# A change to a kernel

A Trainium2 kernel in Tile for eight cores. Each change is traced through the code before it is run; then its result is given, and at the end why.

## The inputs

From the reference program:

~~~python
kernel_name = 'mk_recurrent_d1_jaxref_r4_187eda'
~~~

The reference program's inputs, by name, type and shape, before any split over the cores:

~~~text
L0_attn_x: bfloat16 [2, 2048, 512]
L0_attn_norm_w: bfloat16 [512]
L0_attn_norm_b: bfloat16 [512]
L0_attn_x_proj_w: bfloat16 [256, 512]
L0_attn_dt_proj_w: bfloat16 [512, 128]
L0_attn_dt_proj_b: bfloat16 [512]
L0_attn_A_log: bfloat16 [512, 64]
L0_attn_D_param: bfloat16 [512]
L0_attn_out_proj_w: bfloat16 [512, 512]
L0_ffn_wa: bfloat16 [512, 16]
L0_ffn_rg: bfloat16 [16, 512, 256]
L0_ffn_rgb: bfloat16 [16, 256]
L0_ffn_rw1: bfloat16 [16, 512, 256]
L0_ffn_rb1: bfloat16 [16, 256]
L0_ffn_rw2: bfloat16 [16, 256, 512]
L0_ffn_rb2: bfloat16 [16, 512]
L0_ffn_sg: bfloat16 [2, 512, 256]
L0_ffn_sgb: bfloat16 [2, 256]
L0_ffn_sw1: bfloat16 [2, 512, 256]
L0_ffn_sb1: bfloat16 [2, 256]
L0_ffn_sw2: bfloat16 [2, 256, 512]
L0_ffn_sb2: bfloat16 [2, 512]
~~~

## The kernel

This version passes the check below. Parts that the changes do not touch are left out, as marked.

~~~python
from concourse import mybir
import concourse.bass as bass
from concourse.masks import make_identity
from concourse.kernels.custom_comms.mesh import tile_mesh_allgather_device, tile_mesh_alltoall_device
F32 = mybir.dt.float32
BF = mybir.dt.bfloat16
AF = mybir.ActivationFunctionType
ALU = mybir.AluOpType
RG = [list(range(8))]
EPS = 1e-5
NT = 16
NR = 4
ND = 5
E_R, E_S = 16, 2
def input_shard_spec():
    own = ("core_b", "hbm")
    return {
        "L0_attn_dt_proj_w": (own, None),
        "L0_attn_dt_proj_b": (own,),
        "L0_attn_A_log": (own, None),
    }
def kernel(tc, ins, outs):
    nc = tc.nc
    V, A, G, T, S = nc.vector, nc.scalar, nc.gpsimd, nc.tensor, nc.sync
# ... lines 25 to 31 left out
    with tc.sbuf_pool(name="const", bufs=1) as cp, \
         tc.sbuf_pool(name="work", bufs=2) as wp, \
         tc.tile_pool(name="dram", bufs=1, space=bass.MemoryType.DRAM) as dp, \
# ... lines 35 to 37 left out
        def mtile(shape, dtype=F32):
            return psM.tile(shape, dtype, tag="m", name="m")
        A.preload_act_table_set("natural_log_exp_and_others")
        ident = cp.tile([128, 128], BF, name="ident")
        make_identity(nc, ident[:])
        ones = cp.tile([1, 128], BF, name="ones")
        V.memset(ones[:], 1.0)
        al = wp.tile([128, 64], BF, name="al", bufs=1)
# ... lines 46 to 49 left out
        ae = wp.tile([128, 64], BF, name="ae", bufs=1)
        A.activation(ae[:], al[:], AF.Exp)
        hm = wp.tile([128, 2], F32, name="hm", bufs=1)
        V.tensor_reduce(hm[:], ident[:].rearrange("p (s h c) -> p h s c", s=4, h=2), axis=mybir.AxisListType.XY, op=ALU.add)
        Ast = cp.tile([128, 128], BF, name="Ast")
        for h in range(2):
            V.tensor_scalar(Ast[:, 64 * h:64 * h + 64], ae[:], hm[:, h:h + 1], -1.0, op0=ALU.mult, op1=ALU.mult)
        selq = cp.tile([64, 2, 128], BF, name="selq")
# ... lines 58 to 60 left out
        onec = cp.tile([64, 1], BF, name="onec")
        V.memset(onec[:], 1.0)
        nw = cp.tile([128, 4], BF, name="nw")
        nb = cp.tile([128, 4], BF, name="nb")
        dpar = cp.tile([128, 4], BF, name="dpar")
        for t_, k_ in ((nw, "attn_norm_w"), (nb, "attn_norm_b"), (dpar, "attn_D_param")):
            S.dma_start(out=t_[:], in_=g[k_].rearrange("(k p) -> p k", p=128))
        nwf = cp.tile([128, 4], F32, name="nwf")
        V.tensor_copy(nwf[:], nw[:])
        dparf = cp.tile([128, 4], F32, name="dparf")
        V.tensor_copy(dparf[:], dpar[:])
        wown = cp.tile([128, 128], BF, name="wown")
        bown = cp.tile([128, 128], BF, name="bown")
        wob = wp.tile([128, 2, 128], BF, name="wob", bufs=1)
        dtb = cp.tile([1, 128], BF, name="dtb")
        S.dma_start(out=wob[:, 0, :], in_=g["attn_norm_w"][bass.ds(qoff, 128)].partition_broadcast(128))
        S.dma_start(out=wob[:, 1, :], in_=g["attn_norm_b"][bass.ds(qoff, 128)].partition_broadcast(128))
        def perm(t2):
            return t2.rearrange("p (h s c) -> p s h c", h=2, s=4)
        for t_, k_ in ((wown, 0), (bown, 1)):
            V.tensor_copy(t_[:].rearrange("p (s h c) -> p s h c", s=4, h=2), perm(wob[:, k_, :]))
        S.dma_start(out=dtb[:], in_=g["attn_dt_proj_b"].unsqueeze(0))
        xpw = wp.tile([128, 2, 512], BF, name="xpw", tag="big", bufs=1)
        S.dma_start(out=xpw[:], in_=g["attn_x_proj_w"].rearrange("(a p) d -> p a d", p=128))
        wdr = cp.tile([128, 4, 128], BF, name="wdr")
        wB = cp.tile([128, 4, 64], BF, name="wB")
        wCd = cp.tile([128, 4, 2, 64], BF, name="wCd")
        wBd = cp.tile([128, 4, 2, 64], BF, name="wBd")
        wraw = wp.tile([128, 4, 256], BF, name="wraw", tag="xsT", bufs=1)
# ... lines 90 to 102 left out
        bdr = cp.tile([128, 1], F32, name="bdr")
        V.tensor_copy(bdr[:], psb[:, 0:1])
        bBn = cp.tile([128, 1], F32, name="bBn")
        bCn = cp.tile([128, 1], F32, name="bCn")
        bBbc = cp.tile([1, 64], BF, name="bBbc")
        for j, (dst, lo) in enumerate(((bBn, 128), (bCn, 192))):
# ... lines 109 to 117 left out
        dtw = wp.tile([128, 128], BF, name="dtw", bufs=1)
        S.dma_start(out=dtw[:], in_=g["attn_dt_proj_w"])
        dtwT = cp.tile([128, 128], BF, name="dtwT")
        ps = mtile([128, 128], BF)
        T.transpose(ps[:], dtw[:], ident[:])
        V.tensor_copy(dtwT[:].rearrange("p (s h c) -> p s h c", s=4, h=2), perm(ps[:]))
        dtbp = cp.tile([1, 128], BF, name="dtbp")
        V.tensor_copy(dtbp[:].rearrange("p (s h c) -> p s h c", s=4, h=2), perm(dtb[:]))
        bdD = [dp.tile([2, 64 * 4160], BF, name=f"bdD{i}") for i in range(ND)]
        XD = [dp.tile([2, 8, 17408], BF, name=f"XD{i}") for i in range(ND)]
        bcD = [dp.tile([128, 64], BF, name=f"bcD{i}") for i in range(ND)]
        zt = wp.tile([128, 512], BF, name="zt", bufs=1)
        G.memset(zt[:], 0.0)
        def zero_fill(i):
            for e in range(2):
                S.dma_start(out=XD[i][e, :, 0:16384].rearrange("g (p f) -> p g f", p=32),
                            in_=zt[0:32].unsqueeze(1).to_broadcast([32, 8, 512]))
            for h in range(2):
                S.dma_start(out=bdD[i][h, 0:64 * 4096].rearrange("(p a f) -> p a f", p=64, a=8),
                            in_=zt[0:64].unsqueeze(1).to_broadcast([64, 8, 512]))
        NB = 6
        Cw = [[cp.tile([128, 64, 32], BF, name=f"Cw{i}_{o}") for o in range(2)] for i in range(1)]
        B2s = [cp.tile([128, 128], BF, name=f"B2s{i}") for i in range(NB)]
# ... lines 141 to 145 left out
        Hb = [cp.tile([128, 2 + 4096], BF, name=f"H{i}") for i in range(2)]
        p1 = cp.tile([128, 4096], BF, name="p1")
        for i in range(2):
            G.memset(Hb[i][:, 0:2], 0.0)
        carry0 = cp.tile([128, 2, 16], BF, name="carry0")
        V.memset(carry0[:], 0.0)
        def rstd(var, n, both, nm):
            v1 = wp.tile([128, n], F32, name=nm + "v1")
            V.tensor_scalar(v1[:], var, EPS, None, op0=ALU.add)
            if both:
                rv = wp.tile([128, n], F32, name=nm + "rv")
# ... lines 157 to 159 left out
            ln = wp.tile([128, n], F32, name=nm + "ln")
            A.activation(ln[:], v1[:], AF.Ln)
            r = wp.tile([128, n], F32, name=nm + "r")
# ... lines 163 to 165 left out
        def front(i0, n):
            W = n * 128
            xt = wp.tile([128, 2, 512], BF, name="xt")
            xo = wp.tile([128, 2, 128], BF, name="xo")
# ... lines 170 to 176 left out
            st = wp.tile([128, 4, 6], F32, name="st")
            mv = wp.tile([128, 4, 2], F32, name="mv")
# ... lines 179 to 185 left out
            xso = wp.tile([128, 2, 128], BF, name="xso")
# ... lines 187 to 192 left out
            xsT = wp.tile([128, 4, 256], BF, name="xsT", bufs=1)
# ... lines 194 to 202 left out
            drT = wp.tile([128, 256], BF, name="drT", bufs=1)
# ... lines 204 to 208 left out
            Cn = wp.tile([128, 256], BF, name="Cn", bufs=3)
# ... lines 210 to 214 left out
            Bn = wp.tile([128, 2, 64], BF, name="Bn", bufs=3)
            A.activation(Bn[:, 0:n, :], ps[:, 0:W].rearrange("p (n o t) -> p n o t", n=n, o=2)[:, :, 0, :], AF.Identity, bias=bBn[:, 0:1])
            yield
            bcp = wp.tile([64, 2, 64], BF, name="bcp", bufs=1)
# ... lines 219 to 222 left out
            qs = wp.tile([64, 2], F32, name="qs", bufs=4)
# ... lines 224 to 229 left out
            rz = wp.tile([128, 2, 128], F32, name="rz", bufs=1)
            A.activation(rz[:, 0:n, :], psz[:, 0:n, :], AF.Relu)
            nz = wp.tile([128, 2, 128], F32, name="nz", bufs=1)
# ... lines 233 to 237 left out
            dt = wp.tile([128, 2, 128], BF, name="dt", bufs=1)
            V.tensor_tensor(dt[:, 0:n, :], rz[:, 0:n, :], nz[:, 0:n, :], op=ALU.add)
            dtx = wp.tile([128, 2, 128], BF, name="dtx", bufs=4)
            V.tensor_tensor(dtx[:, 0:n, :], dt[:, 0:n, :], xso[:, 0:n, :], op=ALU.mult)
            yield
            for j in range(n):
# ... lines 244 to 249 left out
                dtD = wp.tile([128, 2, 64], BF, name="dtD", bufs=3)
                A.activation(dtD[:].rearrange("p o t -> p (o t)"), psd[:], AF.Copy)
                for e in range(2):
                    S.dma_start(out=XD[i % ND][e].rearrange("g (c w) -> g c w", c=16)[:, :, 0:64],
                                in_=dtD[:, e, :])
                yield
                psd = mtile([128, 64], BF)
                T.transpose(psd[:], dtx[0:64, j, :], ident[0:64, 0:64])
                dx1 = wp.tile([128, 64], BF, name="dx1")
                A.activation(dx1[:], psd[:], AF.Copy)
                S.dma_start(out=bcD[i % ND][:], in_=dx1[:])
                yield
                psq = mtile([128, 64])
                for h in range(2):
                    for k in range(4):
                        T.matmul(psq[64 * h:64 * h + 64, :], xsT[:, k, j * 128 + 64:j * 128 + 128], wB[:, k, :], start=(k == 0), stop=False)
                    T.matmul(psq[64 * h:64 * h + 64, :], ones[:, 0:64], bBbc[:], start=False, stop=True)
                B2 = B2s[i % NB]
                for h in range(2):
                    A.activation(B2[64 * h:64 * h + 64, 64 * h:64 * h + 64], psq[64 * h:64 * h + 64, :], AF.Copy)
                fr[i] = (qs, Bn, Cn, j, B2, dtx)
                yield
        ysb_t = {}
        bd_t = {}
        cout_t = {}
        hst = {}
        def fl(t4):
            return t4[:].rearrange("p G c t -> p (G c) t")
        def mine(k):
            return fr[k // 2], 16 * (k % 2)
        def load(i):
            X = wp.tile([128, 2, 1024], BF, name="X", bufs=2)
            for e in range(2):
                S.dma_start(out=X[:, e, :], in_=XD[i % ND][e, :, 0:16384].rearrange("g (c f) -> g c f", c=16))
            bd = wp.tile([128, 64, 64], BF, name="bd", bufs=2)
            for h in range(2):
                S.dma_start(out=bd[64 * h:64 * h + 64].rearrange("p t c -> p (t c)"), in_=bdD[i % ND][h, 0:64 * 4096].rearrange("(p f) -> p f", p=64))
            bd_t[i] = bd, X
        def pre_u1(k):
            i, gh = k // 2, k % 2
            qs, Bn, Cn, j, B2, dtx = fr[i]
            bc = wp.tile([128, 2, 16, 64], BF, name="bc")
            for h in range(2):
                for Gi in range(2):
                    r0 = 64 * Gi + 32 * gh + 16 * h
                    S.dma_start(out=bc[64 * h:64 * h + 64, Gi].rearrange("p c t -> p (c t)"),
                                in_=bcD[i % ND][r0:r0 + 16, :].rearrange("c t -> (c t)").partition_broadcast(64))
            u1 = wp.tile([128, 2, 16, 64], BF, name="u1", bufs=2)
            G.tensor_tensor(fl(u1), fl(bc), Bn[:, j, :].unsqueeze(1).to_broadcast([128, 32, 64]), op=ALU.mult)
            hst.setdefault(k, {})["u1"] = u1
        def expo(k, e, jb):
            i, gh = k // 2, k % 2
            if jb == 0:
                hst.setdefault(k, {})[e] = wp.tile([128, 2, 16, 64], BF, name=f"E{e}", bufs=(1, 1, 2)[e])
            Eo = hst[k][e]
            pa = psA.tile([128, 2, 512], F32, name="pa")
            X = bd_t[i][1]
            xs_ = ((0,), (1,), (0, 1))[e]
            for n_, o in enumerate(xs_):
                for Gi in range(2):
                    r0 = 64 * Gi + 32 * gh
                    T.matmul(pa[:, Gi, :], Ast[r0:r0 + 32, :], X[r0:r0 + 32, o, jb * 512:(jb + 1) * 512],
                             start=(n_ == 0), stop=(n_ == len(xs_) - 1), tile_position=(r0, 0))
            A.activation(Eo[:, :, jb * 8:jb * 8 + 8, :].rearrange("p G c t -> p G (c t)"), pa[:], AF.Exp)
        def mcorr(k):
            d = hst[k]
            m = wp.tile([128, 2, 16, 64], BF, name="mm", bufs=1)
            V.tensor_tensor(fl(m), fl(d[1]), fl(d["u1"]), op=ALU.mult)
            corr = wp.tile([128, 2, 16], BF, name="corr")
            d["cin"] = cout_t.pop(k - 2) if k >= 2 else carry0
            V.tensor_tensor(corr[:], d[2][:, :, :, 0], d["cin"][:], op=ALU.mult)
            G.memset(d[2][:, :, :, 0], 0.0)
            d["m"], d["corr"] = m, corr
        def pvm(k, b8):
            d = hst[k]
            i, gh = k // 2, k % 2
            Gi, jb = b8 // 2, b8 % 2
            js = slice(jb * 8, jb * 8 + 8)
            cb = Gi * 32 + gh * 16 + jb * 8
            pv = psV.tile([128, 8, 64], F32, name="pv")
            T.matmul(pv[:], fr[i][4][:], bd_t[i][0][:, :, cb:cb + 8].rearrange("p t c -> p c t"), start=True, stop=False)
            T.matmul(pv[:].rearrange("p c t -> p (c t)"), ident[:], d["m"][:, Gi, js, :].rearrange("p c t -> p (c t)"), start=False, stop=False)
            T.matmul(pv[:, :, 0], ident[:], d["corr"][:, Gi, js], start=False, stop=True)
            d["pv", b8] = pv
        def scan(k, b8):
            d = hst[k]
            Gi, jb = b8 // 2, b8 % 2
            o0 = 1 + (k % 2) * 2048 + b8 * 512
            V.tensor_tensor_scan(Hb[k // 2 % 2][:, o0:o0 + 512],
                                 d[2][:, Gi, jb * 8:jb * 8 + 8, :].rearrange("p c t -> p (c t)"),
                                 d.pop(("pv", b8))[:].rearrange("p c t -> p (c t)"), initial=0.0, op0=ALU.mult, op1=ALU.add)
        def p1f(k):
            d = hst[k]
            H = Hb[k // 2 % 2]
            o0 = (k % 2) * 2048
            pk = p1[:, o0:o0 + 2048]
            V.tensor_tensor(pk, d[0][:].rearrange("p G c t -> p (G c t)"), H[:, o0:o0 + 2048], op=ALU.mult)
            V.tensor_tensor(pk.rearrange("p (G c t) -> p G c t", G=2, c=16)[:, :, :, 0], d[0][:, :, :, 0], d["cin"][:], op=ALU.mult)
            cout = wp.tile([128, 2, 16], BF, name="cout", bufs=4)
            G.tensor_copy(cout[:], H[:, 1 + o0:2049 + o0].rearrange("p (G c t) -> p G c t", G=2, c=16)[:, :, :, 63])
            cout_t[k] = cout
            hst.pop(k)
        def ccopy(i):
            qs, Bn, Cn, j, B2, dtx = fr[i]
            for o in range(2):
                for h in range(2):
                    dst = Cw[0][o][64 * h:64 * h + 64].rearrange("p (a t) m -> p a (t m)", a=4)[:, :, h:h + 15 * 34 + 1:34]
                    A.activation(dst, Cn[64 * h:64 * h + 64, j * 128 + 64 * o:j * 128 + 64 * o + 64].rearrange("p (a b) -> p a b", a=4), AF.Copy)
        def contract(i):
            qs, Bn, Cn, j, B2, dtx = fr[i]
            rd = i // 4
            if i % 4 == 0:
                ysb_t[rd] = wp.tile([128, 8, 64], BF, name="ysb", bufs=3)
            Sq = wp.tile([64, 2, 128], BF, name="Sq")
            V.tensor_scalar(Sq[:], selq[:], qs[:, j:j + 1], None, op0=ALU.mult)
            py = mtile([128, 2, 64])
            def at(base, t):
                return base.rearrange("p (gh G c t) -> p G gh c t", gh=2, G=2, c=16)[:, :, :, :, t]
            for o, src in ((1, Hb[i % 2][:, 1:4097]), (0, p1[:])):
                if o == 0:
                    for h in range(2):
                        T.matmul(py[:, 0, :], Sq[:, h, :], dtx[0:64, j, :].rearrange("p (s h c) -> p h s c", s=4, h=2)[:, h],
                                 start=(h == 0), stop=False, skip_group_check=True)
                for b in range(16):
                    for a in range(4):
# ... lines 375 to 380 left out
        LAST = 2 * NT - 1
        def cycle(k):
            if k % 2 and k >= 1 and (k + 3) // 2 < NT:
                load((k + 3) // 2)
# ... lines 385 to 417 left out
        xown = cp.tile([128, 4, 512], BF, name="xown")
        xn1 = cp.tile([128, 4, 512], BF, name="xn1")
        xn1T = cp.tile([128, 4, 512], BF, name="xn1T")
        gt = cp.tile([128, 4, 512], BF, name="gt")
        def ffn():
            for rd in range(NR):
                for bb in range(2):
                    S.dma_start(out=xown[64 * bb:64 * bb + 64, rd, :],
                                in_=xf[bass.DynSlice(bb * 2048 + rd * 512 + (pid // 2) * 128 + pid % 2, 64, 2), :])
            st = wp.tile([128, 4, 6], F32, name="st")
            mv = wp.tile([128, 4, 2], F32, name="mv")
            for j in range(4):
                V.bn_stats(st[:, j, :], xown[:, j, :])
                V.bn_aggr(mv[:, j, :], st[:, j, :])
            r = rstd(mv[:, :, 1], 4, False, "o")
            for j in range(4):
                V.tensor_scalar(xn1[:, j, :], xown[:, j, :], mv[:, j, 0:1], r[:, j:j + 1], op0=ALU.subtract, op1=ALU.mult)
                ps = mtile([128, 4, 128], BF)
                for k in range(4):
                    T.transpose(ps[:, k, :], xn1[:, j, k * 128:(k + 1) * 128], ident[:])
                V.tensor_copy(xn1T[:, :, j * 128:(j + 1) * 128], ps[:])
                yield
            wa = wp.tile([128, 4, 16], BF, name="wa", bufs=1)
            S.dma_start(out=wa[:], in_=g["ffn_wa"].rearrange("(k p) e -> p k e", p=128))
            psl = mtile([128, 4, 16])
            for j in range(4):
                for k in range(4):
                    T.matmul(psl[:, j, :], xn1T[:, k, j * 128:(j + 1) * 128], wa[:, k, :], start=(k == 0), stop=(k == 3))
            aff = wp.tile([128, 4, 16], F32, name="aff", bufs=1)
            A.activation(aff[:], psl[:], AF.Exp, scale=-1.0)
            V.tensor_scalar(aff[:], aff[:], 1.0, None, op0=ALU.add)
            V.reciprocal(aff[:], aff[:])
            yield
            iot = wp.tile([128, 16], F32, name="iot", bufs=1)
            G.iota(iot[:], pattern=[[1, 16]], base=0, channel_multiplier=0, allow_small_or_imprecise_dtypes=True)
            comb = wp.tile([128, 4, 18], BF, name="comb", bufs=1)
            V.memset(comb[:], 1.0)
            for j in range(4):
                m8 = wp.tile([128, 8], F32, name="m8")
                V.max(m8[:], aff[:, j, :])
                ssum = wp.tile([128, 1], F32, name="ssum")
                V.tensor_tensor(ssum[:], m8[:, 0:1], m8[:, 1:2], op=ALU.add)
                V.reciprocal(ssum[:], ssum[:])
                i8 = wp.tile([128, 8], mybir.dt.uint32, name="i8")
                V.max_index(i8[:], m8[:], aff[:, j, :])
                i8f = wp.tile([128, 2], F32, name="i8f")
                V.tensor_copy(i8f[:], i8[:, 0:2])
                oh = wp.tile([128, 16], F32, name="oh")
                V.tensor_scalar(oh[:], iot[:], i8f[:, 0:1], None, op0=ALU.is_equal)
                V.scalar_tensor_tensor(oh[:], iot[:], i8f[:, 1:2], oh[:], op0=ALU.is_equal, op1=ALU.add)
                V.scalar_tensor_tensor(comb[:, j, 0:16], oh[:], ssum[:, 0:1], aff[:, j, :], op0=ALU.mult, op1=ALU.mult)
                yield
            combT = cp.tile([18, 512], BF, name="combT")
            for j in range(4):
                ps = mtile([18, 128], BF)
                T.transpose(ps[:], comb[:, j, :], ident[:])
                V.tensor_copy(combT[:, j * 128:(j + 1) * 128], ps[:])
            cD = dp.tile([18, 512], BF, name="cD")
            S.dma_start(out=cD[:], in_=combT[:])
            gbt = cp.tile([128, 18, 2], F32, name="gbt")
            b1t = cp.tile([128, 18, 2], F32, name="b1t")
            gbr = wp.tile([36, 128], BF, name="gbr", bufs=1)
            b1r = wp.tile([36, 128], BF, name="b1r", bufs=1)
            for t_, dst, rn, sn in ((gbr, gbt, "ffn_rgb", "ffn_sgb"), (b1r, b1t, "ffn_rb1", "ffn_sb1")):
                S.dma_start(out=t_[0:32, :], in_=g[rn].rearrange("e (a f) -> (e a) f", a=2))
                S.dma_start(out=t_[32:36, :], in_=g[sn].rearrange("e (a f) -> (e a) f", a=2))
                ps = mtile([128, 36], BF)
                T.transpose(ps[:], t_[:], ident[0:36, 0:36])
                V.tensor_copy(dst[:].rearrange("p e a -> p (e a)"), ps[:])
            b2 = cp.tile([18, 512], BF, name="b2")
            S.dma_start(out=b2[0:16, :], in_=g["ffn_rb2"])
            S.dma_start(out=b2[16:18, :], in_=g["ffn_sb2"])
            acc = cp.tile([128, 4, 512], F32, name="acc")
            for j in range(4):
                po = mtile([128, 512])
                T.matmul(po[:], combT[:, j * 128:(j + 1) * 128], b2[:], start=True, stop=False)
                T.matmul(po[:], ident[:], xn1[:, j, :], start=False, stop=True)
                V.tensor_copy(acc[:, j, :], po[:])
                yield
            ffs.update(gbt=gbt, b1t=b1t, acc=acc, cD=cD)
        ffs = {}
        def ffn_phase(es):
            gbt, b1t, acc, cD = ffs["gbt"], ffs["b1t"], ffs["acc"], ffs["cD"]
            ne = len(es)
            yh = wp.tile([128, 2, 3, 2, 512], BF, name="yh", tag="big", bufs=1)
            yall, h1all = yh[:, 0], yh[:, 1]
            w2all = wp.tile([128, 3, 2, 512], BF, name="w2all", bufs=1)
            cbc = wp.tile([128, 3, 512], BF, name="cbc", bufs=1)
            nr = len([e for e in es if e < 16])
            S.dma_start(out=cbc[:, 0:nr, :].rearrange("p e t -> p (e t)"), in_=cD[es[0]:es[0] + nr, :].rearrange("e t -> (e t)").partition_broadcast(128))
            for n_, e in enumerate(es):
                rg, r1, r2, ee = (g["ffn_rg"], g["ffn_rw1"], g["ffn_rw2"], e) if e < 16 else (g["ffn_sg"], g["ffn_sw1"], g["ffn_sw2"], e - 16)
                wg = wp.tile([128, 4, 256], BF, name="wg")
                w1 = wp.tile([128, 4, 256], BF, name="w1")
                S.dma_start(out=wg[:], in_=rg[ee].rearrange("(k p) f -> p k f", p=128))
                S.dma_start(out=w1[:], in_=r1[ee].rearrange("(k p) f -> p k f", p=128))
                S.dma_start(out=w2all[:, n_], in_=r2[ee].rearrange("(a p) d -> p a d", p=128))
                for w_, b_, d_ in ((wg, gbt, yall), (w1, b1t, h1all)):
                    for a in range(2):
                        pg = mtile([128, 512])
                        for k in range(4):
                            T.matmul(pg[:], w_[:, k, a * 128:(a + 1) * 128], xn1T[:, k, :], start=(k == 0), stop=(k == 3))
                        A.activation(d_[:, n_, a, :], pg[:], AF.Identity, bias=b_[:, e, a:a + 1])
                        yield
            yf = yall[:, 0:ne].rearrange("p e a t -> p (e a t)")
            gi_ = A.activation(yf, yf, AF.Gelu)
            A.preload_act_table_set("natural_log_exp_and_others")
            yield
            V.tensor_tensor(yf, yf, h1all[:, 0:ne].rearrange("p e a t -> p (e a t)"), op=ALU.mult)
            for n_ in range(nr):
                for a in range(2):
                    G.tensor_tensor(yall[:, n_, a, :], yall[:, n_, a, :], cbc[:, n_, :], op=ALU.mult)
            yield
            for j in range(4):
                po = mtile([128, 512])
                for n_ in range(ne):
                    for a in range(2):
                        T.matmul(po[:], yall[:, n_, a, j * 128:(j + 1) * 128], w2all[:, n_, a, :], start=(n_ == 0 and a == 0), stop=(n_ == ne - 1 and a == 1))
                V.tensor_tensor(acc[:, j, :], acc[:, j, :], po[:], op=ALU.add)
                yield
        def ffn_gate():
            acc = ffs["acc"]
            for j in range(4):
                ex = wp.tile([128, 512], F32, name="ex", bufs=1)
                A.activation(ex[:], acc[:, j, :], AF.Exp, scale=-1.0)
                V.tensor_scalar(ex[:], ex[:], 1.0, None, op0=ALU.add)
                V.reciprocal(ex[:], ex[:])
                V.tensor_tensor(gt[:, j, :], acc[:, j, :], ex[:], op=ALU.mult)
                yield
        WoTp = cp.tile([128, 4, 512], BF, name="WoTp")
        WoTD = cp.tile([128, 4, 512], BF, name="WoTD")
        def prep_out():
            wo = wp.tile([128, 4, 512], BF, name="wo", tag="big", bufs=1)
            S.dma_start(out=wo[:], in_=g["attn_out_proj_w"].rearrange("(a p) d -> p a d", p=128))
            for k in range(4):
                ps = mtile([128, 4, 128], BF)
                for a in range(4):
                    T.transpose(ps[:, a, :], wo[:, a, k * 128:(k + 1) * 128], ident[:])
                V.tensor_scalar(WoTD[:, k, :], ps[:].rearrange("p a o -> p (a o)"), dparf[:, k:k + 1], None, op0=ALU.mult)
                yield
            for qp in range(2):
                for h in range(2):
                    ps = mtile([128, 4, 128], BF)
                    for a in range(4):
                        for q2 in range(2):
                            d0 = (2 * qp + q2) * 128 + h * 64
                            T.transpose(ps[64 * q2:64 * q2 + 64, a, :], wo[:, a, d0:d0 + 64], ident[:])
                    V.tensor_copy(WoTp[:, qp * 2 + h, :], ps[:].rearrange("p a o -> p (a o)"))
                    yield
        def finish(rd):
            ys = ysb_t.pop(rd)
            yr = wp.tile([128, 8, 64], BF, name="yr")
            tile_mesh_alltoall_device(tc, yr[:], ys[:], replica_groups=RG)
            for _ in range(8):
                yield
            yT = wp.tile([128, 4, 128], BF, name="yT")
            ps = mtile([128, 4, 128], BF)
            for rp in range(4):
                T.transpose(ps[:, rp, :], yr[:, 2 * rp:2 * rp + 2, :].rearrange("p r c -> p (r c)"), ident[:])
            V.tensor_copy(yT[:], ps[:])
            yield
            po = mtile([128, 512])
            for k in range(4):
                T.matmul(po[:], xn1T[:, k, rd * 128:(rd + 1) * 128], WoTD[:, k, :], start=(k == 0), stop=False, skip_group_check=True)
            for bb in range(2):
                for qp in range(2):
                    for h in range(2):
                        lhs = yT[:, bb * 2 + qp, :].rearrange("p (t h) -> p h t", h=2)[:, h, :]
                        T.matmul(po[64 * bb:64 * bb + 64, :], lhs, WoTp[:, qp * 2 + h, :], start=False, stop=(qp == 1 and h == 1), skip_group_check=True)
            yield
            sg = wp.tile([128, 512], F32, name="sg", bufs=1)
            V.tensor_tensor(sg[:], po[:], gt[:, rd, :], op=ALU.mult)
            res = wp.tile([128, 512], BF, name="res")
            V.tensor_tensor(res[:], sg[:], xown[:, rd, :], op=ALU.add)
            allr = wp.tile([128, 8, 512], BF, name="allr", tag="big", bufs=1)
            tile_mesh_allgather_device(tc, allr[:], res[:], "R p f -> S p R f", replica_groups=RG)
# ... lines 594 to 596 left out
        def back():
            yield from ffn()
            yield from prep_out()
            for k in range(6):
                yield from ffn_phase(list(range(3 * k, 3 * k + 3)))
            yield from ffn_gate()
            for rd in range(NR):
                while done[0] < 8 * rd + 8:
                    yield
                yield from finish(rd)
        def fronts():
            for i0 in range(2, NT, 2):
                if i0 < ND:
                    for i in range(i0, min(i0 + 2, ND)):
                        zero_fill(i)
                yield from front(i0, 2)
                while done[0] < 2 * i0 - 4:
                    yield
        done = [-1]
        fq, bq = fronts(), back()
        def slot():
            next(fq, None)
            next(bq, None)
        def need(i):
            while i < NT and i not in fr:
                next(fq)
        f0 = front(0, 1)
        next(f0)
        zero_fill(0)
        for _ in f0:
# ... lines 627 to 630 left out
        for _ in f1:
# ... lines 632 to 654 left out
~~~

## The check

Each version is built for the chip and then run in the instruction-level simulator with its race detector on. The run must end, and the outputs must be finite and agree with the reference within bounds. A version can fail by a data race, a semaphore race, a deadlock, NaN or inf, wrong values, a read of memory that it has not written, or a refusal by the build. The simulator fills memory that was never written with NaN and refuses most reads of bytes that still belong to an earlier tile. Tile gives a tile its slot at its first write; tiles of one tag take their slots in the order in which the code first writes them, while other ready work may be reordered; a deadlock over slots is found when the kernel is built.

## Change 1, to the kernel above

~~~diff
--- before.py
+++ after.py
@@ -271,7 +271,6 @@
                 yield
         ysb_t = {}
         bd_t = {}
-        cout_t = {}
         hst = {}
         def fl(t4):
             return t4[:].rearrange("p G c t -> p (G c) t")
@@ -316,9 +315,13 @@
             m = wp.tile([128, 2, 16, 64], BF, name="mm", bufs=1)
             V.tensor_tensor(fl(m), fl(d[1]), fl(d["u1"]), op=ALU.mult)
             corr = wp.tile([128, 2, 16], BF, name="corr")
-            d["cin"] = cout_t.pop(k - 2) if k >= 2 else carry0
-            V.tensor_tensor(corr[:], d[2][:, :, :, 0], d["cin"][:], op=ALU.mult)
-            G.memset(d[2][:, :, :, 0], 0.0)
+            if k >= 2:
+                o0 = 1 + (k % 2) * 2048
+                d["cin"] = Hb[(k // 2 - 1) % 2][:, o0:o0 + 2048].rearrange("p (G c t) -> p G c t", G=2, c=16)[:, :, :, 63]
+            else:
+                d["cin"] = carry0[:]
+            V.tensor_tensor(corr[:], d[2][:, :, :, 0], d["cin"], op=ALU.mult)
+            V.memset(d[2][:, :, :, 0], 0.0)
             d["m"], d["corr"] = m, corr
         def pvm(k, b8):
             d = hst[k]
@@ -344,10 +347,7 @@
             o0 = (k % 2) * 2048
             pk = p1[:, o0:o0 + 2048]
             V.tensor_tensor(pk, d[0][:].rearrange("p G c t -> p (G c t)"), H[:, o0:o0 + 2048], op=ALU.mult)
-            V.tensor_tensor(pk.rearrange("p (G c t) -> p G c t", G=2, c=16)[:, :, :, 0], d[0][:, :, :, 0], d["cin"][:], op=ALU.mult)
-            cout = wp.tile([128, 2, 16], BF, name="cout", bufs=4)
-            G.tensor_copy(cout[:], H[:, 1 + o0:2049 + o0].rearrange("p (G c t) -> p G c t", G=2, c=16)[:, :, :, 63])
-            cout_t[k] = cout
+            V.tensor_tensor(pk.rearrange("p (G c t) -> p G c t", G=2, c=16)[:, :, :, 0], d[0][:, :, :, 0], d["cin"], op=ALU.mult)
             hst.pop(k)
         def ccopy(i):
             qs, Bn, Cn, j, B2, dtx = fr[i]
@@ -435,7 +435,7 @@
                 ps = mtile([128, 4, 128], BF)
                 for k in range(4):
                     T.transpose(ps[:, k, :], xn1[:, j, k * 128:(k + 1) * 128], ident[:])
-                V.tensor_copy(xn1T[:, :, j * 128:(j + 1) * 128], ps[:])
+                A.activation(xn1T[:, :, j * 128:(j + 1) * 128], ps[:], AF.Copy)
                 yield
             wa = wp.tile([128, 4, 16], BF, name="wa", bufs=1)
             S.dma_start(out=wa[:], in_=g["ffn_wa"].rearrange("(k p) e -> p k e", p=128))
@@ -448,34 +448,56 @@
             V.tensor_scalar(aff[:], aff[:], 1.0, None, op0=ALU.add)
             V.reciprocal(aff[:], aff[:])
             yield
-            iot = wp.tile([128, 16], F32, name="iot", bufs=1)
-            G.iota(iot[:], pattern=[[1, 16]], base=0, channel_multiplier=0, allow_small_or_imprecise_dtypes=True)
             comb = wp.tile([128, 4, 18], BF, name="comb", bufs=1)
             V.memset(comb[:], 1.0)
+            oh = wp.tile([128, 2, 4, 16], BF, name="oh", bufs=1)
+            ohs = wp.tile([128, 4, 16], BF, name="ohs", bufs=1)
             for j in range(4):
                 m8 = wp.tile([128, 8], F32, name="m8")
                 V.max(m8[:], aff[:, j, :])
                 ssum = wp.tile([128, 1], F32, name="ssum")
                 V.tensor_tensor(ssum[:], m8[:, 0:1], m8[:, 1:2], op=ALU.add)
                 V.reciprocal(ssum[:], ssum[:])
+                V.tensor_scalar(c12[:, j, :], m8[:, 0:2], ssum[:, 0:1], None, op0=ALU.mult)
                 i8 = wp.tile([128, 8], mybir.dt.uint32, name="i8")
                 V.max_index(i8[:], m8[:], aff[:, j, :])
                 i8f = wp.tile([128, 2], F32, name="i8f")
                 V.tensor_copy(i8f[:], i8[:, 0:2])
-                oh = wp.tile([128, 16], F32, name="oh")
-                V.tensor_scalar(oh[:], iot[:], i8f[:, 0:1], None, op0=ALU.is_equal)
-                V.scalar_tensor_tensor(oh[:], iot[:], i8f[:, 1:2], oh[:], op0=ALU.is_equal, op1=ALU.add)
-                V.scalar_tensor_tensor(comb[:, j, 0:16], oh[:], ssum[:, 0:1], aff[:, j, :], op0=ALU.mult, op1=ALU.mult)
-                yield
-            combT = cp.tile([18, 512], BF, name="combT")
+                for o in range(2):
+                    V.tensor_scalar(oh[:, o, j, :], iot[:], i8f[:, o:o + 1], None, op0=ALU.is_equal)
+                V.tensor_scalar(comb[:, j, 0:16], oh[:, 0, j, :], c12[:, j, 0:1], None, op0=ALU.mult)
+                V.scalar_tensor_tensor(comb[:, j, 0:16], oh[:, 1, j, :], c12[:, j, 1:2], comb[:, j, 0:16], op0=ALU.mult, op1=ALU.add)
+                yield
+            V.tensor_tensor(ohs[:], oh[:, 0], oh[:, 1], op=ALU.add)
+            psp = mtile([128, 5, 16])
+            for j in range(4):
+                for jj in range(j + 1):
+                    T.matmul(psp[:, j, :], (tri if jj == j else ones128)[:], ohs[:, jj, :], start=(jj == 0), stop=(jj == j))
+            for jj in range(4):
+                T.matmul(psp[:, 4, :], ones128[:], ohs[:, jj, :], start=(jj == 0), stop=(jj == 3))
+            base = wp.tile([128, 5, 16], F32, name="base", bufs=1)
+            V.tensor_copy(base[:], psp[:])
+            V.tensor_tensor(base[:, 0:4, :], base[:, 0:4, :], iot512[:].unsqueeze(1).to_broadcast([128, 4, 16]), op=ALU.add)
+            yield
+            dstf = wp.tile([128, 2, 4], F32, name="dstf", bufs=1)
+            for o in range(2):
+                sel = wp.tile([128, 4, 16], F32, name="sel")
+                V.tensor_tensor(sel[:], oh[:, o], base[:, 0:4, :], op=ALU.mult)
+                V.tensor_reduce(dstf[:, o, :], sel[:], axis=mybir.AxisListType.X, op=ALU.add)
+            V.tensor_copy(dsti[:], dstf[:])
+            cntf = wp.tile([128, 1], F32, name="cntf", bufs=1)
+            V.tensor_reduce(cntf[:], base[:, 4, :], axis=mybir.AxisListType.X, op=ALU.max)
+            V.tensor_copy(cnti[:], cntf[:])
+            for j in range(4):
+                for o in range(2):
+                    G.indirect_dma_start(out=Xd[:, :], out_offset=bass.IndirectOffsetOnAxis(ap=dsti[:, o, j:j + 1], axis=0),
+                                         in_=xn1[:, j, :], in_offset=None)
+                yield
             for j in range(4):
                 ps = mtile([18, 128], BF)
                 T.transpose(ps[:], comb[:, j, :], ident[:])
-                V.tensor_copy(combT[:, j * 128:(j + 1) * 128], ps[:])
-            cD = dp.tile([18, 512], BF, name="cD")
-            S.dma_start(out=cD[:], in_=combT[:])
-            gbt = cp.tile([128, 18, 2], F32, name="gbt")
-            b1t = cp.tile([128, 18, 2], F32, name="b1t")
+                A.activation(combT[:, j * 128:(j + 1) * 128], ps[:], AF.Copy)
+                yield
             gbr = wp.tile([36, 128], BF, name="gbr", bufs=1)
             b1r = wp.tile([36, 128], BF, name="b1r", bufs=1)
             for t_, dst, rn, sn in ((gbr, gbt, "ffn_rgb", "ffn_sgb"), (b1r, b1t, "ffn_rb1", "ffn_sb1")):
@@ -483,65 +505,165 @@
                 S.dma_start(out=t_[32:36, :], in_=g[sn].rearrange("e (a f) -> (e a) f", a=2))
                 ps = mtile([128, 36], BF)
                 T.transpose(ps[:], t_[:], ident[0:36, 0:36])
-                V.tensor_copy(dst[:].rearrange("p e a -> p (e a)"), ps[:])
-            b2 = cp.tile([18, 512], BF, name="b2")
+                A.activation(dst[:].rearrange("p e a -> p (e a)"), ps[:], AF.Copy)
             S.dma_start(out=b2[0:16, :], in_=g["ffn_rb2"])
             S.dma_start(out=b2[16:18, :], in_=g["ffn_sb2"])
-            acc = cp.tile([128, 4, 512], F32, name="acc")
+            yield
+        CAP = 512
+        Xd = dp.tile([16 * CAP, 512], BF, name="Xd")
+        Od = dp.tile([16 * CAP, 512], BF, name="Od")
+        iot = cp.tile([128, 16], F32, name="iot")
+        G.iota(iot[:], pattern=[[1, 16]], base=0, channel_multiplier=0, allow_small_or_imprecise_dtypes=True)
+        iot512 = cp.tile([128, 16], F32, name="iot512")
+        G.iota(iot512[:], pattern=[[CAP, 16]], base=0, channel_multiplier=0, allow_small_or_imprecise_dtypes=True)
+        ones128 = cp.tile([128, 128], BF, name="ones128")
+        V.memset(ones128[:], 1.0)
+        tri = cp.tile([128, 128], BF, name="tri")
+        G.affine_select(out=tri[:], in_=ones128[:], pattern=[[1, 128]], compare_op=ALU.is_gt, fill=0.0, base=0, channel_multiplier=-1)
+        c12 = cp.tile([128, 4, 2], F32, name="c12")
+        dsti = cp.tile([128, 2, 4], mybir.dt.uint32, name="dsti")
+        cnti = cp.tile([128, 1], mybir.dt.uint32, name="cnti")
+        combT = cp.tile([18, 512], BF, name="combT")
+        gbt = cp.tile([128, 18, 2], F32, name="gbt")
+        b1t = cp.tile([128, 18, 2], F32, name="b1t")
+        b2 = cp.tile([18, 512], BF, name="b2")
+        acc = cp.tile([128, 4, 512], F32, name="acc")
+        def wload(e):
+            rg, r1, ee = (g["ffn_rg"], g["ffn_rw1"], e) if e < 16 else (g["ffn_sg"], g["ffn_sw1"], e - 16)
+            wg = wp.tile([128, 4, 256], BF, name="wg")
+            w1 = wp.tile([128, 4, 256], BF, name="w1")
+            S.dma_start(out=wg[:], in_=rg[ee].rearrange("(k p) f -> p k f", p=128))
+            S.dma_start(out=w1[:], in_=r1[ee].rearrange("(k p) f -> p k f", p=128))
+            return wg, w1
+        def w2load(e):
+            r2, ee = (g["ffn_rw2"], e) if e < 16 else (g["ffn_sw2"], e - 16)
+            w2 = wp.tile([128, 2, 512], BF, name="w2", bufs=3)
+            S.dma_start(out=w2[:], in_=r2[ee].rearrange("(a p) d -> p a d", p=128))
+            return w2
+        def xload(e, ch):
+            xe = wp.tile([128, 512], BF, name="xe")
+            S.dma_start(out=xe[:], in_=Xd[e * CAP + ch * 128:e * CAP + ch * 128 + 128, :])
+            return xe
+        def pre_routed(e, ws, xe, gp, hp):
+            xeT = wp.tile([128, 4, 128], BF, name="xeT")
+            ps = mtile([128, 4, 128], BF)
+            for k in range(4):
+                T.transpose(ps[:, k, :], xe[:, k * 128:(k + 1) * 128], ident[:])
+            A.activation(xeT[:], ps[:], AF.Copy)
+            yield
+            for w_, b_, d_ in ((ws[0], gbt, gp), (ws[1], b1t, hp)):
+                pg = mtile([128, 2, 128])
+                for a in range(2):
+                    for k in range(4):
+                        T.matmul(pg[:, a, :], w_[:, k, a * 128:(a + 1) * 128], xeT[:, k, :], start=(k == 0), stop=(k == 3))
+                for a in range(2):
+                    A.activation(d_[:, a, :], pg[:, a, :], AF.Identity, bias=b_[:, e, a:a + 1])
+                yield
+        def pre_shared(e, ws, gp, hp):
+            for w_, b_, d_ in ((ws[0], gbt, gp), (ws[1], b1t, hp)):
+                for a in range(2):
+                    pg = mtile([128, 512])
+                    for k in range(4):
+                        T.matmul(pg[:], w_[:, k, a * 128:(a + 1) * 128], xn1T[:, k, :], start=(k == 0), stop=(k == 3))
+                    A.activation(d_[:, a, :], pg[:], AF.Identity, bias=b_[:, e, a:a + 1])
+                    yield
+        def out_routed(e, ch, y, w2):
+            po = mtile([128, 512])
+            for a in range(2):
+                T.matmul(po[:], y[:, a, :], w2[:, a, :], start=(a == 0), stop=(a == 1))
+            ob = wp.tile([128, 512], BF, name="ob")
+            A.activation(ob[:], po[:], AF.Copy)
+            S.dma_start(out=Od[e * CAP + ch * 128:e * CAP + ch * 128 + 128, :], in_=ob[:])
+            yield
+        def moe():
+            ws = wload(16)
+            for ph in range(2):
+                es = [16, 17, 0, 1, 2, 3] if ph == 0 else list(range(4, 16))
+                yh = wp.tile([128, 2, 3072], BF, name="yh", tag="big", bufs=1)
+                view = {}
+                off = 0
+                for e in es:
+                    n = 1024 if e >= 16 else 256
+                    view[e] = [yh[:, q, off:off + n].rearrange("p (a t) -> p a t", a=2) for q in range(2)]
+                    off += n
+                xe = xload(es[0], 0) if es[0] < 16 else None
+                for n_, e in enumerate(es):
+                    nxt = es[n_ + 1] if n_ + 1 < len(es) else (4 if ph == 0 else None)
+                    wn = wload(nxt) if nxt is not None else None
+                    xn = xload(nxt, 0) if nxt is not None and nxt < 16 and n_ + 1 < len(es) else None
+                    if e >= 16:
+                        yield from pre_shared(e, ws, *view[e])
+                    else:
+                        yield from pre_routed(e, ws, xe, *view[e])
+                    ws, xe = wn, xn
+                A.activation(yh[:, 0, :], yh[:, 0, :], AF.Gelu)
+                if ph == 1:
+                    overflow()
+                A.preload_act_table_set("natural_log_exp_and_others")
+                w2n = w2load(es[0])
+                w2s = []
+                for n_, e in enumerate(es):
+                    gp, hp = view[e]
+                    G.tensor_tensor(gp, gp, hp, op=ALU.mult)
+                    if n_ == 0:
+                        yield
+                        yield
+                    w2, w2n = w2n, (w2load(es[n_ + 1]) if n_ + 1 < len(es) else None)
+                    if e >= 16:
+                        w2s.append(w2)
+                        if e == 17:
+                            yield
+                            for j in range(4):
+                                for hf in range(2):
+                                    cs = slice(hf * 256, hf * 256 + 256)
+                                    ts = slice(j * 128, j * 128 + 128)
+                                    po = mtile([128, 256])
+                                    T.matmul(po[:], ident[:], xn1[:, j, cs], start=True, stop=False)
+                                    T.matmul(po[:], combT[:, ts], b2[:, cs], start=False, stop=False)
+                                    for q in range(2):
+                                        for a in range(2):
+                                            T.matmul(po[:], view[16 + q][0][:, a, ts], w2s[q][:, a, cs], start=False, stop=(q == 1 and a == 1))
+                                    A.activation(acc[:, j, cs], po[:], AF.Copy)
+                                    yield
+                    else:
+                        yield from out_routed(e, 0, gp, w2)
+        def overflow():
+            cnt = nc.values_load(cnti[0:1, 0:1], min_val=0, max_val=512)
+            with tc.If(cnt > 128):
+                for ch in range(1, CAP // 128):
+                    for e in range(16):
+                        yo = wp.tile([128, 2, 2, 128], BF, name="yo", bufs=1)
+                        for _ in pre_routed(e, wload(e), xload(e, ch), yo[:, 0], yo[:, 1]):
+                            pass
+                        A.activation(yo[:, 0], yo[:, 0], AF.Gelu)
+                        V.tensor_tensor(yo[:, 0], yo[:, 0], yo[:, 1], op=ALU.mult)
+                        for _ in out_routed(e, ch, yo[:, 0], w2load(e)):
+                            pass
+        def ffn_gate():
+            gts = []
+            def gather(j):
+                gs = []
+                for o in range(2):
+                    gg = wp.tile([128, 512], BF, name=f"gg{o}")
+                    G.indirect_dma_start(out=gg[:], out_offset=None, in_=Od[:, :],
+                                         in_offset=bass.IndirectOffsetOnAxis(ap=dsti[:, o, j:j + 1], axis=0))
+                    gs.append(gg)
+                gts.append(gs)
+            gather(0)
+            gather(1)
+            for _ in range(5):
+                yield
             for j in range(4):
-                po = mtile([128, 512])
-                T.matmul(po[:], combT[:, j * 128:(j + 1) * 128], b2[:], start=True, stop=False)
-                T.matmul(po[:], ident[:], xn1[:, j, :], start=False, stop=True)
-                V.tensor_copy(acc[:, j, :], po[:])
-                yield
-            ffs.update(gbt=gbt, b1t=b1t, acc=acc, cD=cD)
-        ffs = {}
-        def ffn_phase(es):
-            gbt, b1t, acc, cD = ffs["gbt"], ffs["b1t"], ffs["acc"], ffs["cD"]
-            ne = len(es)
-            yh = wp.tile([128, 2, 3, 2, 512], BF, name="yh", tag="big", bufs=1)
-            yall, h1all = yh[:, 0], yh[:, 1]
-            w2all = wp.tile([128, 3, 2, 512], BF, name="w2all", bufs=1)
-            cbc = wp.tile([128, 3, 512], BF, name="cbc", bufs=1)
-            nr = len([e for e in es if e < 16])
-            S.dma_start(out=cbc[:, 0:nr, :].rearrange("p e t -> p (e t)"), in_=cD[es[0]:es[0] + nr, :].rearrange("e t -> (e t)").partition_broadcast(128))
-            for n_, e in enumerate(es):
-                rg, r1, r2, ee = (g["ffn_rg"], g["ffn_rw1"], g["ffn_rw2"], e) if e < 16 else (g["ffn_sg"], g["ffn_sw1"], g["ffn_sw2"], e - 16)
-                wg = wp.tile([128, 4, 256], BF, name="wg")
-                w1 = wp.tile([128, 4, 256], BF, name="w1")
-                S.dma_start(out=wg[:], in_=rg[ee].rearrange("(k p) f -> p k f", p=128))
-                S.dma_start(out=w1[:], in_=r1[ee].rearrange("(k p) f -> p k f", p=128))
-                S.dma_start(out=w2all[:, n_], in_=r2[ee].rearrange("(a p) d -> p a d", p=128))
-                for w_, b_, d_ in ((wg, gbt, yall), (w1, b1t, h1all)):
-                    for a in range(2):
-                        pg = mtile([128, 512])
-                        for k in range(4):
-                            T.matmul(pg[:], w_[:, k, a * 128:(a + 1) * 128], xn1T[:, k, :], start=(k == 0), stop=(k == 3))
-                        A.activation(d_[:, n_, a, :], pg[:], AF.Identity, bias=b_[:, e, a:a + 1])
-                        yield
-            yf = yall[:, 0:ne].rearrange("p e a t -> p (e a t)")
-            gi_ = A.activation(yf, yf, AF.Gelu)
-            A.preload_act_table_set("natural_log_exp_and_others")
-            yield
-            V.tensor_tensor(yf, yf, h1all[:, 0:ne].rearrange("p e a t -> p (e a t)"), op=ALU.mult)
-            for n_ in range(nr):
-                for a in range(2):
-                    G.tensor_tensor(yall[:, n_, a, :], yall[:, n_, a, :], cbc[:, n_, :], op=ALU.mult)
-            yield
-            for j in range(4):
-                po = mtile([128, 512])
-                for n_ in range(ne):
-                    for a in range(2):
-                        T.matmul(po[:], yall[:, n_, a, j * 128:(j + 1) * 128], w2all[:, n_, a, :], start=(n_ == 0 and a == 0), stop=(n_ == ne - 1 and a == 1))
-                V.tensor_tensor(acc[:, j, :], acc[:, j, :], po[:], op=ALU.add)
-                yield
-        def ffn_gate():
-            acc = ffs["acc"]
-            for j in range(4):
+                for o in range(2):
+                    V.scalar_tensor_tensor(acc[:, j, :], gts[j][o][:], c12[:, j, o:o + 1], acc[:, j, :], op0=ALU.mult, op1=ALU.add)
+                if j + 2 < 4:
+                    gather(j + 2)
+                yield
                 ex = wp.tile([128, 512], F32, name="ex", bufs=1)
                 A.activation(ex[:], acc[:, j, :], AF.Exp, scale=-1.0)
-                V.tensor_scalar(ex[:], ex[:], 1.0, None, op0=ALU.add)
-                V.reciprocal(ex[:], ex[:])
+                A.activation(ex[:], ex[:], AF.Ln, bias=1.0)
+                A.activation(ex[:], ex[:], AF.Exp, scale=-1.0)
+                yield
                 V.tensor_tensor(gt[:, j, :], acc[:, j, :], ex[:], op=ALU.mult)
                 yield
         WoTp = cp.tile([128, 4, 512], BF, name="WoTp")
@@ -585,7 +707,7 @@
                         lhs = yT[:, bb * 2 + qp, :].rearrange("p (t h) -> p h t", h=2)[:, h, :]
                         T.matmul(po[64 * bb:64 * bb + 64, :], lhs, WoTp[:, qp * 2 + h, :], start=False, stop=(qp == 1 and h == 1), skip_group_check=True)
             yield
-            sg = wp.tile([128, 512], F32, name="sg", bufs=1)
+            sg = wp.tile([128, 512], F32, name="sg", tag="ex", bufs=1)
             V.tensor_tensor(sg[:], po[:], gt[:, rd, :], op=ALU.mult)
             res = wp.tile([128, 512], BF, name="res")
             V.tensor_tensor(res[:], sg[:], xown[:, rd, :], op=ALU.add)
@@ -597,8 +719,7 @@
         def back():
             yield from ffn()
             yield from prep_out()
-            for k in range(6):
-                yield from ffn_phase(list(range(3 * k, 3 * k + 3)))
+            yield from moe()
             yield from ffn_gate()
             for rd in range(NR):
                 while done[0] < 8 * rd + 8:
~~~

### Trace

1. Hunks in order.
 - `cout_t` is dropped. `mcorr` takes `cin` as a strided view of `Hb[(k // 2 - 1) % 2]`, and its memset moves from G to V. `p1f` loses `cout`.
 - `ffn`: the `xn1T` copy goes to ScalarE. Routing now builds `oh`, `ohs`, `c12`, `psp`, `base`, `dsti`, `cnti`, and scatters `xn1` into `Xd`. The transposes go out through ScalarE, and `cD` goes.
 - New closure-level tiles: `Xd`, `Od` (DRAM, 8192 x 512), `iot`, `iot512`, `ones128`, `tri` and others.
 - `ffn_phase` becomes `wload`, `w2load`, `xload`, `pre_routed`, `pre_shared`, `out_routed`, `moe`, `overflow`.
 - `ffn_gate` gathers from `Od` and uses Ln/Exp. `sg` takes tag `ex`. `back` calls `moe`.

2. `cin` as a live view. For k=2, `(2//2-1)%2 = 0` with `o0 = 1`, so `Hb[0][:, 1:2049]`, last t of each of 32 channels: what scan(0) wrote. For k=3, `o0 = 2049`, so scan(1). For k=30, `(15-1)%2 = 0`, and scan(28) wrote Hb[14%2=0]. The old `cout` copied the same elements. Can scan(k+2) overwrite them before `p1f(k)` reads again? It writes Hb[(k//2+1)%2], the same buffer. The call order sits in `cycle`, which is partly left out. The old `cout_t.pop(k - 2)` forced p1f(k-2) before mcorr(k), so p1f(k) precedes mcorr(k+2), whose corr feeds pvm(k+2) and then scan(k+2). That order survives if the call order is unchanged, and the diff shows no hunk in `cycle`. Tile adds the write-after-read wait on Hb.

3. The memset on V follows V's own read of `d[2][:, :, :, 0]`; Tile orders the pair. Both operands are SBUF from partition 0, so quadrants match.

4. Routing ranks. `tri` keeps ones where f - p > 0, so `tri[p, t] = 1` for t > p. The matmul gives, for token t, the count of earlier p in the block. For j=0 there is one matmul, for j=3 three with `ones128` and then `tri`: an exclusive rank over 512 tokens. `psp` is 80 fp32 columns, 320 B, in one bank. Each group starts only after the previous one finished; its `start` clears bits in the bank but not data, as the PSUM page of the Trainium skill states, and finished groups add no more. Slot 4 holds totals. Adding `iot512` gives e*512 + rank, at most 8191, exact in fp32. The two choices of a token are different experts, so scatter rows are unique.

5. Scatter and names. `iot`, `tri`, `ones128`, `c12`, `dsti`, `Xd` are defined after `ffn` in the text, but `ffn` is a generator whose body first runs through `next(bq)`, later in the kernel. They are bound by then, and the iotas, memset and affine_select write the constants before use. `Xd` is a different name from the list `XD`. Eight scatters of 128 rows each go out: 4 values of j times 2 of o.

6. What does `xload` read, and who wrote it? `S.dma_start(out=xe[:], in_=Xd[e * CAP + ch * 128:e * CAP + ch * 128 + 128, :])` takes all 128 rows of a chunk, unconditionally. `moe` calls it with ch=0 for e=0..15: 16 * 128 = 2048 rows. The only writer of `Xd` in the whole diff is the scatter, and it writes 8 * 128 = 1024 distinct rows. `zero_fill` writes `XD` and `bdD`, not `Xd`; `Xd` is a new name, so the unprinted, untouched lines cannot write it. Thus at least 2048 - 1024 = 1024 of the rows read were never written, on any input and any schedule. For an average expert, rank 64 to 127 of its chunk is untouched.

7. Does any line keep that harmless? Ordering does not help: Tile makes the load wait for the scatter, but the bytes are absent. If the read is let through, those `xe` rows hold NaN. In `pre_routed` they go through `T.transpose`. Were NaN moved as data, token t would stay in column t, through `pg`, the Gelu, the product, and row t of `po` and `Od`; the gather picks only rows in `dsti`, which are written. So the final output might stay finite in that case. If the transpose were evaluated as a product with the identity, NaN times 0 would spoil the whole chunk. Either way the DMA source contains unwritten bytes, which the stated check counts as a failure in itself, and NaN then sits in `xe`, `yh` and `ob`.

8. Slots in `moe`. `w2` has 3 slots: in phase 0, experts 16, 17 and 0 are live at n_=1; expert 1 is loaded at n_=2, after the shared matmuls of 16 and 17. `xe` holds current and next in 2 slots, and `wg`/`w1` do likewise. At the end of phase 0, `wload(4)` carries over. In phase 1, `ws` is None before `overflow`, which uses one set at a time. `gg0`/`gg1` have 2 slots, and `gather(j + 2)` follows the use of j. No cycle is visible.

9. Sizes. `yh` is 2 * 3072 * 2 = 12288 B, the same as the old 2 * 3 * 2 * 512 * 2. Phase 0 views end at 2 * 1024 + 4 * 256 = 3072; phase 1 at 12 * 256 = 3072. The main growth elsewhere is `xe`, `xeT`, `ob` at 2048 B each, `gg` 4096 B, `yo` 1024 B, against mainly 3072 B from `cbc` and 2048 B from `sg` sharing `ex`. The net is several KiB; the total is not formed here.

10. Gate arithmetic. exp(-log(1 + exp(-acc))) is the sigmoid, in the set that holds both exp and ln. `acc` gets xn1, biases and shared experts by ScalarE Copy, then c12-weighted gathers. Row sets match: counts of at most 128 are covered by ch=0, larger ones by the `tc.If` branch, which rereads chunks of `Xd` in the same unfilled way. GpSimd touches only SBUF in the new products.

11. Weighing. The carry view and the `tc.If` block depend on unseen lines and are only possible concerns. The `Xd` read is certain: 2048 rows loaded, 1024 rows written, no fill anywhere. It is met at the first `xload(0, 0)` whose chunk is not full, ahead of any output comparison. The forecast is a refusal or failure for reading memory that was never written, with NaN on the way as its nearest alternative name.

Verdict before the run: it reads memory that it has not written, or goes out of bounds (chance of passing: 12 in 100).

### Result

The version produced NaN or inf.

~~~text
concourse.bass_interp.WorkerFailure: Worker process crashed during simulation: 1 (exit code 1), 2 (exit code 1), 3 (exit code 1), 4 (exit code 1), 5 (exit code 1), 6 (exit code 1), 7 (exit code 1), 8 (exit code 1)
Worker 1 raised bass_rust.NonfiniteError: Xd_302 has 25600 nan elements, 39.0625%
(The other workers' errors are in this exception's `raised`, and on stderr.)
~~~

## Trying a fix

Step 6 found it. The message's 25600 NaN elements in `Xd_302` are 39.0625% of 65536, one 128 x 512 `xload` chunk: 50 rows never scattered, 78 written. `Xd` needs finite values in every row before the scatters, including the chunks that `overflow` loads.

~~~diff
--- before.py
+++ after.py
@@ -512,4 +512,6 @@
         CAP = 512
         Xd = dp.tile([16 * CAP, 512], BF, name="Xd")
+        S.dma_start(out=Xd[:, :].rearrange("(c p) f -> p c f", p=128),
+                    in_=zt[:].unsqueeze(1).to_broadcast([128, 64, 512]))
         Od = dp.tile([16 * CAP, 512], BF, name="Od")
         iot = cp.tile([128, 16], F32, name="iot")
~~~

The fill covers 64 * 128 = 8192 rows, all of `Xd`, and takes no new SBUF. It stands before the first `next(bq)`, so Tile orders the scatters after it. Padding rows stay finite through `pre_routed`. The risk is a second fault: the gathers name all of `Od`, of which only some chunks are written, although `dsti` picks written rows, and the carry view depends on `cycle`, partly left out. A pass is somewhat likelier than not. Chance of passing: 64 in 100.

The patched version passed the check.

The run confirms that filling `Xd` ends the NaN stop and that the rest of change 1 passes with it; the patched version was not run on a chip. The patch ends the read of unwritten rows. As far as the printed code shows, the gathered values are the same with or without the fill, so it mainly satisfies the check. All 8192 rows are written before any scatter, though 6144 are loaded only under `tc.If(cnt > 128)`, and whether that branch ran is not shown. `Od` needs no fill, because `gather` takes only rows named in `dsti`.

## Why change 1 failed

The deciding rule comes from the check: never-written memory is filled with NaN, and loading such rows, as `xload` does here from `Xd`, fails a version, even where the values computed from them are never used. Before the change nothing of this kind could be read: each expert took its tokens straight from `xn1T`, whose 512 columns are all written by the four copies in `ffn`.

On a chip the unfilled rows would hold leftover bytes that stay in their own token columns and are never gathered, so only the checker objects, as far as the printed code shows; a NaN leftover crossing `T.transpose` is not run.

The trace in hindsight. Step 6 decided it and holds, and the message bears it out for one chunk, near the average of 64 written rows that the step implies. Step 7's doubt about how NaN passes the transpose is not settled: the failing run stopped at `Xd`, and the patched version has no NaN there. Step 10's second case, unfilled chunks in the `tc.If` branch, is a real gap in the failing version's text, and the patched version fills them. Step 2 rested on the left-out part of `cycle`; the patched version keeps the carry view as it was and passed. Step 9's space total stayed unformed, and the build did succeed.

To carry over. When a change replaces dense compute with a scatter into a padded DRAM buffer that is read back in fixed-size chunks, count the rows written against the rows read, and look for a fill that covers the difference in every branch.
